# A change to a kernel

A Trainium2 kernel in raw Bass. Each change is traced through the code before it is run; then its result is given, and at the end why.

## The inputs

From the reference program:

~~~python
kernel_name = 'mk_dlrm_tower_d1_rec_r8_7ca2cd'
~~~

The reference program's inputs, by name, type and shape:

~~~text
dense_ctx: float32 [512, 16]
ids: int32 [512, 24]
tbl_0: float32 [1000, 16]
tbl_1: float32 [1000, 16]
tbl_2: float32 [1000, 16]
tbl_3: float32 [1000, 16]
tbl_4: float32 [125000, 16]
tbl_5: float32 [1250, 16]
tbl_6: float32 [1000, 16]
tbl_7: float32 [1000, 16]
tbl_8: float32 [1250, 16]
tbl_9: float32 [1250, 16]
tbl_10: float32 [1000, 16]
tbl_11: float32 [12500, 16]
tbl_12: float32 [12500, 16]
tbl_13: float32 [125000, 16]
tbl_14: float32 [1000, 16]
tbl_15: float32 [1000, 16]
tbl_16: float32 [12500, 16]
tbl_17: float32 [12500, 16]
tbl_18: float32 [1000, 16]
tbl_19: float32 [1000, 16]
tbl_20: float32 [125000, 16]
tbl_21: float32 [12500, 16]
tbl_22: float32 [1250, 16]
tbl_23: float32 [125000, 16]
W_top1: float32 [208, 512]
b_top1: float32 [512]
W_top2: float32 [512, 256]
b_top2: float32 [256]
W_top3: float32 [256, 1]
L0_rec_W0: float32 [576, 64]
L0_rec_W1: float32 [1536, 64]
L0_rec_W2: float32 [1536, 64]
~~~

## The kernel

This version passes the check below.

~~~python
from contextlib import ExitStack
import numpy as np
import concourse.bass as bass
from concourse import mybir
B, F, D = 512, 24, 16
H = 64
SMALL = 4
SIZES = [16] * SMALL + [32] * 14
UNITS = len(SIZES)
STARTS = [sum(SIZES[:u]) for u in range(UNITS)]
LAST = UNITS - 1
SWITCH = 5
WARM = 10
FIRST_STORES = 3
EARLY_STORES = {3: 5, 4: 6, 5: 7, 6: 8}
LATE_STORES = {0: 3, 1: 4, 6: 9, 7: 10, 8: 11, 9: 12, 10: 13, 11: 14, 12: 15, 13: 16, 14: 17}
UB = max(SIZES)
NS = UB // 2 * D
NU = 2 * NS
U, V, I, J = 8, 16, 3, 4
ROW = UB * I * D
BO = 16
BY_V, BY_U = I + 1, I
COLS = B * F // 128
AXB, RXB, X0B = 4, 3, 4
GB = 8
FH = F // 2
GC = (FH + 1) * GB
M1, M2 = 512, 256
Q1, Q2 = M1 // 128, M2 // 128
BODY = STARTS[LAST]
def dlrm_tower(nc, table, ids, dense_t, w0a, w0b, w1, w2, wt1, bt1, wt2, bt2, wt3,
               sel, eye, mask, x0_rows, out):
    f32, i32 = mybir.dt.float32, mybir.dt.int32
    ALU, ACT, AX = mybir.AluOpType, mybir.ActivationFunctionType, mybir.AxisListType
    def products(u, i):
        return I * u + i + 1
    def landed(u, buffers, transfers):
        return 16 * transfers * (u // buffers + 1)
    with ExitStack() as ctx:
        def sb(name, shape, dt=f32):
            return ctx.enter_context(nc.sbuf_tensor(name, shape, dt))
        def psum(name, shape):
            return ctx.enter_context(nc.psum_tensor(name, shape, f32))
        def sem(name):
            return ctx.enter_context(nc.semaphore(name))
        ids_sb = sb("ids_sb", [128, 2, COLS], i32)
        idx_sb = sb("idx_sb", [128, COLS], i32)
        w0a_sb = sb("w0a_sb", [128, I, H])
        w0b_sb = sb("w0b_sb", [128, I, H])
        w0_sb = sb("w0_sb", [128, I, H])
        w1_sb = sb("w1_sb", [128, I, J, H])
        w2_sb = sb("w2_sb", [128, FH, H])
        wt1a_sb = sb("wt1a_sb", [128, M1])
        wt1b_sb = sb("wt1b_sb", [H + D, M1])
        wt2_sb = sb("wt2_sb", [128, Q1, M2])
        wt3_sb = sb("wt3_sb", [128, Q2])
        bt1_sb = sb("bt1_sb", [128, Q1])
        bt2_sb = sb("bt2_sb", [128, Q2])
        sel_sb = sb("sel_sb", [128, 2, 128])
        eye_sb = sb("eye_sb", [128, 128])
        mask_sb = sb("mask_sb", [128, GB])
        emb = sb("emb", [128, COLS, D])
        ax = sb("ax", [128, AXB, ROW])
        rx = sb("rx", [128, RXB, ROW])
        x0i = sb("x0i", [F * UB // GB, X0B, GB * D])
        z1 = sb("z1", [128, 2, I, NU])
        x1_sb = sb("x1_sb", [128, 2, NS])
        z2 = sb("z2", [128, 2, I, J * NU])
        x2_sb = sb("x2_sb", [128, NS])
        x2t = sb("x2t", [128, 2, 128])
        bd = sb("bd", [128, 2, 4, 2, FH + 1, GB])
        g_sb = sb("g_sb", [128, FH + 1, B])
        s1 = sb("s1", [128, B // 2])
        in_a = sb("in_a", [128, B])
        in_b = sb("in_b", [H + D, B])
        h1 = z2[:, 0, 0].rearrange("p (q b) -> p q b", q=Q1)
        h2 = z2[:, 0, 1, 0:Q2 * B].rearrange("p (q b) -> p q b", q=Q2)
        y_sb = sb("y_sb", [1, B])
        ring = psum("ring", [128, 4, 512])
        x1_ps = psum("x1_ps", [128, 512])
        x2_ps = psum("x2_ps", [128, 512])
        ps6 = psum("ps6", [128, 512])
        ps7 = psum("ps7", [128, 512])
        ids_in, mask_in, w0_in, consts_in, w1_in, w_in = (
            sem("ids_in"), sem("mask_in"), sem("w0_in"), sem("consts_in"), sem("w1_in"), sem("w_in"))
        idx_ready = sem("idx_ready")
        gathered = [sem("gathered_%d" % u) for u in range(UNITS)]
        stored = [sem("stored_%d" % u) for u in range(UNITS)]
        ax_in = [sem("ax_in_%d" % b) for b in range(AXB)]
        rx_in = [sem("rx_in_%d" % b) for b in range(RXB)]
        x0i_in = [sem("x0i_in_%d" % b) for b in range(X0B)]
        w0_ready = sem("w0_ready")
        z1_done, l1_done, x1_copied, s1_done = sem("z1_done"), sem("l1_done"), sem("x1_copied"), sem("s1_done")
        rep_done, z2_done, l2_done, x2_copied = sem("rep_done"), sem("z2_done"), sem("l2_done"), sem("x2_copied")
        x0_turned, x2_turned, x2t_copied, bd_done = (
            sem("x0_turned"), sem("x2_turned"), sem("x2t_copied"), sem("bd_done"))
        g_done, g_copied = sem("g_done"), sem("g_copied")
        in_ready_v = sem("in_ready_v")
        z3_done, z3_ready_v, z3_ready_a = sem("z3_done"), sem("z3_ready_v"), sem("z3_ready_a")
        h1_done, h1_ready_v, h1_ready_a = sem("h1_done"), sem("h1_ready_v"), sem("h1_ready_a")
        h2_done, h2_ready_v, h2_ready_a = sem("h2_done"), sem("h2_ready_v"), sem("h2_ready_a")
        y_done, y_ready, y_out = sem("y_done"), sem("y_ready"), sem("y_out")
        block = ctx.enter_context(nc.Block())
        def rows_of(u):
            m = SIZES[u] * D
            return x0_rows[u][0:F * m].rearrange("(f m) -> f m", m=m)
        def store(eng, u):
            n = SIZES[u]
            nb = n // BO
            eng.wait_ge(gathered[u], 16 * I * nb)
            first = STARTS[u] * F // 128
            src = emb[:, first:first + I * nb].rearrange("p (i b) d -> p i (b d)", i=I)
            dst = x0_rows[u][0:F * n * D].rearrange("(i p x) -> p i x", i=I, x=nb * D)
            eng.dma_start(dst, src).then_inc(stored[u], 16)
        @block.sync
        def _(sp):
            def load(u):
                m = SIZES[u] * D
                rows = rows_of(u)
                def by_v(i, first, end):
                    row = 8 * i + first if 8 * i + first < F else 0
                    src = rows[row:row + end - first].rearrange("v (a n) -> v a n", a=1)
                    sp.dma_start(rx[first * U:end * U, u % RXB, i * m:(i + 1) * m],
                                 src.to_broadcast([end - first, U, m])).then_inc(rx_in[u % RXB], 16)
                def by_u(i):
                    src = rows[i * U:(i + 1) * U].rearrange("(a u) n -> a u n", a=1)
                    sp.dma_start(ax[:, u % AXB, i * m:(i + 1) * m],
                                 src.to_broadcast([V, U, m])).then_inc(ax_in[u % AXB], 16)
                sp.wait_ge(stored[u], 16)
                if u >= RXB:
                    sp.wait_ge(z1_done, u - RXB + 1)
                by_v(0, 0, V)
                by_v(1, 0, V)
                by_v(2, 0, U)
                by_v(2, U, V)
                if u >= AXB:
                    sp.wait_ge(z2_done, products(u - AXB, I - 1))
                for i in range(I):
                    by_u(i)
                if u >= X0B:
                    sp.wait_ge(x0_turned, u - X0B + 1)
                k = F * SIZES[u] // GB
                sp.dma_start(x0i[0:k, u % X0B], rows.rearrange("f (q n) -> (f q) n", n=GB * D))\
                    .then_inc(x0i_in[u % X0B], 16)
            sp.dma_start(ids_sb[:], ids).then_inc(ids_in, 16)
            sp.dma_start(w0a_sb[:], w0a).then_inc(w0_in, 16)
            sp.dma_start(w0b_sb[:], w0b).then_inc(w0_in, 16)
            sp.dma_start(mask_sb[:], mask).then_inc(mask_in, 16)
            sp.dma_start(sel_sb[:], sel).then_inc(consts_in, 16)
            sp.dma_start(eye_sb[:], eye).then_inc(consts_in, 16)
            sp.dma_start(w1_sb[:], w1).then_inc(w1_in, 16)
            for u in range(UNITS):
                load(u)
            for dst, src in ((w2_sb, w2), (wt1a_sb, wt1[0:128]), (wt1b_sb, wt1[128:2 * H + H + D]),
                             (wt2_sb, wt2), (wt3_sb, wt3), (bt1_sb, bt1), (bt2_sb, bt2)):
                sp.dma_start(dst[:], src).then_inc(w_in, 16)
            sp.dma_start(in_b[H:H + D], dense_t).then_inc(w_in, 16)
            sp.wait_ge(y_ready, 2)
            sp.dma_start(out, y_sb[:]).then_inc(y_out, 16)
            sp.wait_ge(y_out, 16)
        @block.gpsimd
        def _(pool):
            pool.wait_ge(idx_ready, 1)
            for u in range(UNITS):
                first = STARTS[u] * F // 128
                for g in range(first, first + I * SIZES[u] // 16):
                    nc.gpsimd.indirect_dma_start(
                        out=emb[:, g, :], out_offset=None, in_=table[:, :],
                        in_offset=bass.IndirectOffsetOnAxis(ap=idx_sb[:, g:g + 1], axis=0),
                    ).then_inc(gathered[u], 16)
        @block.vector
        def _(dve):
            def layer1(u):
                n = SIZES[u]
                m = n * I * D
                dve.wait_ge(rx_in[u % RXB], landed(u, RXB, BY_V))
                dve.wait_ge(ax_in[u % AXB], landed(u, AXB, BY_U))
                if u >= 2:
                    dve.wait_ge(l1_done, u - 1)
                nc.vector.tensor_tensor(z1[:, u % 2, :, 0:n * D],
                                        ax[:, u % AXB, 0:m].rearrange("p (i x) -> p i x", i=I),
                                        rx[:, u % RXB, 0:m].rearrange("p (i x) -> p i x", i=I),
                                        ALU.mult).then_inc(z1_done, 1)
            def layer2(u, i):
                n = SIZES[u]
                if i == 0:
                    dve.wait_ge(rep_done, u + 1)
                    if u >= 2:
                        dve.wait_ge(l2_done, u - 1)
                left = ax[:, u % AXB, i * n * D:(i + 1) * n * D].rearrange("p (a s x) -> p a s x", a=1, s=2)
                left = left.to_broadcast([128, J, 2, n // 2 * D])
                right = ring[:].rearrange("p (s h) (j n) -> p (h j) s n", s=2, j=2)
                nc.vector.tensor_tensor(
                    z2[:, u % 2, i, 0:J * n * D].rearrange("p (j s n) -> p j s n", j=J, s=2),
                    right[:, :, :, 0:n // 2 * D], left, ALU.mult).then_inc(z2_done, 1)
            def s1_by_sample(first, end):
                n = SIZES[first]
                at = slice(STARTS[first], STARTS[end - 1] + n)
                half = slice(at.start // 2, at.stop // 2)
                for s in range(2):
                    cp = nc.vector.tensor_copy(
                        in_a[0:H, at].rearrange("p (u s b) -> p u s b", s=2, b=n // 2)[:, :, s],
                        s1[s * H:(s + 1) * H, half].rearrange("p (u b) -> p u b", b=n // 2))
                return cp
            dve.wait_ge(ids_in, 16)
            nc.vector.tensor_tensor(idx_sb[:], ids_sb[:, 0], ids_sb[:, 1], ALU.add).then_inc(idx_ready, 1)
            dve.wait_ge(w0_in, 32)
            nc.vector.tensor_tensor(w0_sb[:], w0a_sb[:], w0b_sb[:], ALU.add).then_inc(w0_ready, 1)
            layer1(0)
            for u in range(UNITS):
                n = SIZES[u]
                layer2(u, 0)
                layer2(u, 1)
                if u <= SWITCH:
                    layer1(u + 1)
                if u == LAST:
                    dve.wait_ge(s1_done, LAST)
                    s1_by_sample(0, SMALL)
                    s1_by_sample(SMALL, LAST)
                layer2(u, 2)
                if SWITCH <= u < LAST - 1:
                    layer1(u + 2)
                dve.wait_ge(x1_copied, u + 1)
                nc.vector.reduce_sum(s1[:, STARTS[u] // 2:(STARTS[u] + n) // 2],
                                     x1_sb[:, u % 2, 0:n // 2 * D].rearrange("p (b d) -> p b d", d=D), AX.X)\
                    .then_inc(s1_done, 1)
            for first, end, units in ((0, BODY, LAST), (BODY, B, UNITS)):
                dve.wait_ge(g_copied, units)
                nc.vector.tensor_copy(in_a[H:2 * H, first:end], g_sb[H:2 * H, FH, first:end]).then_inc(in_ready_v, 1)
                if first == 0:
                    dve.wait_ge(s1_done, UNITS)
                    s1_by_sample(LAST, UNITS)
            dve.wait_ge(z3_done, 1)
            nc.vector.tensor_copy(in_b[0:H, B // 2:B], x2_ps[H:2 * H, 0:B // 2]).then_inc(z3_ready_v, 1)
            for q in range(1, Q1, 2):
                dve.wait_ge(h1_done, q + 1)
                nc.vector.tensor_scalar(h1[:, q], ring[:, q], bt1_sb[:, q:q + 1], 0.0,
                                        ALU.add, ALU.max).then_inc(h1_ready_v, 1)
            dve.wait_ge(h2_done, 2)
            for c in range(2):
                at = slice(c * B // 2, (c + 1) * B // 2)
                nc.vector.tensor_scalar(h2[:, 1, at], x2_ps[:, at], bt2_sb[:, 1:2], 0.0, ALU.add, ALU.max)\
                    .then_inc(h2_ready_v, 1)
            for c, bank in enumerate((ps6, ps7)):
                dve.wait_ge(y_done, c + 1)
                nc.vector.tensor_copy(y_sb[:, c * B // 2:(c + 1) * B // 2], bank[c * H:c * H + 1, 0:B // 2])\
                    .then_inc(y_ready, 1)
        @block.tensor
        def _(pe):
            def main1(u):
                ns = SIZES[u] // 2 * D
                pe.wait_ge(z1_done, u + 1)
                if u >= 1:
                    pe.wait_ge(x1_copied, u)
                for i in range(I):
                    for s in range(2):
                        mm = nc.tensor.matmul(x1_ps[s * H:(s + 1) * H, 0:ns], w0_sb[:, i],
                                              z1[:, u % 2, i, s * ns:(s + 1) * ns], start=(i == 0), stop=(i == I - 1))
                mm.then_inc(l1_done, 1)
            def replicate(u):
                ns = SIZES[u] // 2 * D
                pe.wait_ge(x1_copied, u + 1)
                if u >= 1:
                    pe.wait_ge(z2_done, products(u - 1, I - 1))
                for jj in range(2):
                    for t in range(4):
                        at = slice(t * 32, (t + 1) * 32)
                        mm = nc.tensor.matmul(ring[:, t, jj * NS:jj * NS + ns], sel_sb[at, jj], x1_sb[at, u % 2, 0:ns],
                                              start=True, stop=True)
                mm.then_inc(rep_done, 1)
            def main2(u, i):
                ns = SIZES[u] // 2 * D
                if i == 0 and u >= 1:
                    pe.wait_ge(x2_copied, u)
                pe.wait_ge(z2_done, products(u, i))
                for j in range(J):
                    for s in range(2):
                        at = slice((2 * j + s) * ns, (2 * j + s + 1) * ns)
                        mm = nc.tensor.matmul(x2_ps[s * H:(s + 1) * H, 0:ns], w1_sb[:, i, j], z2[:, u % 2, i, at],
                                              start=(i == 0 and j == 0), stop=(i == I - 1 and j == J - 1))
                if i == I - 1:
                    mm.then_inc(l2_done, 1)
            def x0_by_column(u):
                k = F * SIZES[u] // GB
                pe.wait_ge(x0i_in[u % X0B], landed(u, X0B, 1))
                if u >= 1:
                    pe.wait_ge(bd_done, u)
                nc.tensor.transpose(ps7[:, 4 * GC:4 * GC + k], x0i[0:k, u % X0B], eye_sb[0:k, 0:k])\
                    .then_inc(x0_turned, 1)
            def x2_by_column(u):
                pe.wait_ge(x2_copied, u + 1)
                if u >= 1:
                    pe.wait_ge(x2t_copied, u)
                for g in range(SIZES[u] // 16):
                    tp = nc.tensor.transpose(ps6[:, g * 128:(g + 1) * 128],
                                             x2_sb[:, g * 128:(g + 1) * 128], eye_sb[:])
                tp.then_inc(x2_turned, 1)
            def outer_sums(u):
                groups = SIZES[u] // 16
                pe.wait_ge(bd_done, min(u + 2, UNITS))
                pe.wait_ge(x2t_copied, u + 1)
                if u >= 1:
                    pe.wait_ge(g_copied, u)
                for s in range(2):
                    for g in range(groups):
                        q = s * groups + g
                        for c in range(2):
                            mm = nc.tensor.matmul(ps7[c * H:(c + 1) * H, q * GC:(q + 1) * GC],
                                                  x2t[:, g, s * H:(s + 1) * H],
                                                  bd[:, u % 2, q, c].rearrange("p k b -> p (k b)"),
                                                  start=True, stop=True)
                mm.then_inc(g_done, 1)
            def mlp_in_a(q, first, end):
                nc.tensor.matmul(ring[:, q, first:end], wt1a_sb[:, q * 128:(q + 1) * 128],
                                 in_a[:, first:end], start=(first == 0), stop=False)
            pe.wait_ge(consts_in, 32)
            pe.wait_ge(w0_ready, 1)
            pe.wait_ge(stored[0], 16)
            for k in range(WARM):
                nc.tensor.matmul(ring[:, k % 4, 0:256], eye_sb[:], sel_sb[:].rearrange("p j n -> p (j n)"),
                                 start=True, stop=True)
            main1(0)
            replicate(0)
            pe.wait_ge(w1_in, 16)
            for u in range(UNITS):
                if u >= 1:
                    main2(u - 1, 2)
                if u >= 2:
                    outer_sums(u - 2)
                x0_by_column(u)
                if SWITCH < u < LAST:
                    main1(u + 1)
                main2(u, 0)
                if u >= 1:
                    x2_by_column(u - 1)
                main2(u, 1)
                if u <= SWITCH:
                    main1(u + 1)
                if u < LAST:
                    replicate(u + 1)
            outer_sums(LAST - 1)
            main2(LAST, 2)
            pe.wait_ge(w_in, 16 * 8)
            pe.wait_ge(in_ready_v, 1)
            mlp_in_a(0, 0, BODY)
            mlp_in_a(1, 0, BODY)
            x2_by_column(LAST)
            mlp_in_a(2, 0, BODY)
            outer_sums(LAST)
            mlp_in_a(3, 0, BODY)
            pe.wait_ge(g_copied, UNITS)
            for k in range(FH):
                for c, bank in enumerate((x1_ps, x2_ps)):
                    mm = nc.tensor.matmul(bank[c * H:(c + 1) * H, 0:B // 2], w2_sb[:, k],
                                          g_sb[:, k, c * B // 2:(c + 1) * B // 2],
                                          start=(k == 0), stop=(k == FH - 1))
            mm.then_inc(z3_done, 1)
            pe.wait_ge(in_ready_v, 2)
            for q in range(Q1):
                mlp_in_a(q, BODY, B)
            pe.wait_ge(z3_ready_a, 1)
            pe.wait_ge(z3_ready_v, 1)
            for q in range(Q1):
                nc.tensor.matmul(ring[:, q], wt1b_sb[:, q * 128:(q + 1) * 128], in_b[:], start=False, stop=True)\
                    .then_inc(h1_done, 1)
            for m, bank in enumerate((x1_ps, x2_ps)):
                for q in range(Q1):
                    if m == 0:
                        pe.wait_ge((h1_ready_a, h1_ready_v)[q % 2], q // 2 + 1)
                    mm = nc.tensor.matmul(bank[:], wt2_sb[:, q, m * 128:(m + 1) * 128], h1[:, q],
                                          start=(q == 0), stop=(q == Q1 - 1))
                mm.then_inc(h2_done, 1)
            pe.wait_ge(h2_ready_a, 1)
            for c, bank in enumerate((ps6, ps7)):
                nc.tensor.matmul(bank[c * H:c * H + 1, 0:B // 2], wt3_sb[:, 0:1], h2[:, 0, c * B // 2:(c + 1) * B // 2],
                                 start=True, stop=False)
            for c, bank in enumerate((ps6, ps7)):
                pe.wait_ge(h2_ready_v, c + 1)
                nc.tensor.matmul(bank[c * H:c * H + 1, 0:B // 2], wt3_sb[:, 1:2], h2[:, 1, c * B // 2:(c + 1) * B // 2],
                                 start=False, stop=True).then_inc(y_done, 1)
        @block.scalar
        def _(act):
            def copy(dst, src):
                return nc.scalar.activation(dst, src, ACT.Copy)
            def x1_copy(u):
                ns = SIZES[u] // 2 * D
                act.wait_ge(l1_done, u + 1)
                if u >= 2:
                    act.wait_ge(rep_done, u - 1)
                    act.wait_ge(s1_done, u - 1)
                copy(x1_sb[:, u % 2, 0:ns], x1_ps[:, 0:ns]).then_inc(x1_copied, 1)
            def x2_copy(u):
                ns = SIZES[u] // 2 * D
                act.wait_ge(l2_done, u + 1)
                if u >= 1:
                    act.wait_ge(x2_turned, u)
                copy(x2_sb[:, 0:ns], x2_ps[:, 0:ns]).then_inc(x2_copied, 1)
            def x2t_copy(u):
                act.wait_ge(x2_turned, u + 1)
                if u >= 1:
                    act.wait_ge(g_done, u)
                m = SIZES[u] // 16 * 128
                copy(x2t[:].rearrange("p g c -> p (g c)")[:, 0:m], ps6[:, 0:m]).then_inc(x2t_copied, 1)
            def bd_build(u):
                q = SIZES[u] // GB
                act.wait_ge(x0_turned, u + 1)
                if u >= 2:
                    act.wait_ge(g_done, u - 1)
                src = ps7[:, 4 * GC:4 * GC + F * q].rearrange("p (c k q) -> p q c k", c=2, q=q)
                for b in range(GB):
                    cp = nc.scalar.activation(bd[:, u % 2, 0:q, :, 0:FH, b], src, ACT.Copy, scale=mask_sb[:, b:b + 1])
                cp.then_inc(bd_done, 1)
            def g_copy(u):
                q = SIZES[u] // GB
                act.wait_ge(g_done, u + 1)
                act.wait_ge(x0_turned, min(u + 3, UNITS))
                copy(g_sb[:, :, STARTS[u]:STARTS[u] + SIZES[u]].rearrange("p k (q b) -> p q k b", b=GB),
                     ps7[:, 0:q * GC].rearrange("p (q k b) -> p q k b", q=q, b=GB)).then_inc(g_copied, 1)
            act.wait_ge(mask_in, 16)
            copy(bd[:, :, :, :, FH, :].rearrange("p a q c b -> p (a q c) b"),
                 mask_sb[:].rearrange("p (a b) -> p a b", a=1).to_broadcast([128, 16, GB]))
            for u in range(FIRST_STORES):
                store(act, u)
            x1_copy(0)
            for u in range(UNITS):
                if u >= 1:
                    x2_copy(u - 1)
                if u >= 2:
                    g_copy(u - 2)
                if u in EARLY_STORES:
                    store(act, EARLY_STORES[u])
                if SWITCH < u < LAST:
                    x1_copy(u + 1)
                bd_build(u)
                if u >= 1:
                    x2t_copy(u - 1)
                if u in LATE_STORES:
                    store(act, LATE_STORES[u])
                if u <= SWITCH:
                    x1_copy(u + 1)
            g_copy(LAST - 1)
            x2_copy(LAST)
            x2t_copy(LAST)
            g_copy(LAST)
            act.wait_ge(z3_done, 1)
            copy(in_b[0:H, 0:B // 2], x1_ps[0:H, 0:B // 2]).then_inc(z3_ready_a, 1)
            act.wait_ge(w_in, 16 * 8)
            for q in range(0, Q1, 2):
                act.wait_ge(h1_done, q + 1)
                nc.scalar.activation(h1[:, q], ring[:, q], ACT.Relu, bias=bt1_sb[:, q:q + 1])\
                    .then_inc(h1_ready_a, 1)
            act.wait_ge(h2_done, 1)
            nc.scalar.activation(h2[:, 0], x1_ps[:], ACT.Relu, bias=bt2_sb[:, 0:1]).then_inc(h2_ready_a, 1)
def kernel(**inputs):
    import concourse.bacc as _bacc
    from concourse.bass_utils import run_bass_kernel_spmd as _run
    x = {k: np.asarray(v) for k, v in inputs.items()}
    tables = [x[f"tbl_{f}"] for f in range(F)]
    starts = np.cumsum([0] + [t.shape[0] for t in tables[:-1]]).astype(np.int32)
    ids_g = np.zeros((128, 2, COLS), np.int32)
    for u, n in enumerate(SIZES):
        nb = n // BO
        rows = x["ids"][STARTS[u]:STARTS[u] + n].reshape(BO, nb, I, U)
        first = STARTS[u] * F // 128
        ids_g[:, 0, first:first + I * nb] = rows.transpose(3, 0, 2, 1).reshape(128, I * nb)
        field_starts = np.broadcast_to(starts.reshape(I, U).T[:, None, :, None], (U, BO, I, nb))
        ids_g[:, 1, first:first + I * nb] = field_starts.reshape(128, I * nb)
    w0 = x["L0_rec_W0"].reshape(F, F, H)
    w0a = np.zeros((V, U, I, H), w0.dtype)
    w0b = np.zeros((V, U, I, H), w0.dtype)
    for v in range(V):
        for u in range(U):
            for i in range(I):
                f, h = 8 * i + u, 8 * ((i + v // 8) % I) + v % 8
                w0a[v, u, i] = w0[f, h]
                if v >= 8:
                    w0b[v, u, i] = w0[h, f]
    w1 = x["L0_rec_W1"].reshape(I, U, J, V, H).transpose(3, 1, 0, 2, 4).reshape(128, I, J, H)
    w2 = x["L0_rec_W2"].reshape(2, FH, H, H).transpose(0, 2, 1, 3).reshape(128, FH, H)
    sel = np.zeros((4, 2, V, 2, V, U), np.float32)
    for v in range(V):
        for j in range(2):
            sel[:, j, v, j, v, :] = 1
    mask = np.zeros((128, GB), np.float32)
    for p in range(128):
        mask[p, p // D] = 1
    arrays = {
        "table": np.concatenate(tables, axis=0),
        "ids": ids_g,
        "dense_t": x["dense_ctx"].T,
        "w0a": w0a.reshape(128, I, H), "w0b": w0b.reshape(128, I, H), "w1": w1, "w2": w2,
        "wt1": x["W_top1"], "bt1": x["b_top1"].reshape(Q1, 128).T,
        "wt2": x["W_top2"].reshape(Q1, 128, M2).transpose(1, 0, 2), "bt2": x["b_top2"].reshape(Q2, 128).T,
        "wt3": x["W_top3"].reshape(Q2, 128).T,
        "sel": sel.reshape(128, 2, 128), "eye": np.eye(128, dtype=np.float32), "mask": mask,
    }
    arrays = {k: np.ascontiguousarray(v) for k, v in arrays.items()}
    nc = _bacc.Bacc("TRN2", target_bir_lowering=False, num_devices=1)
    aps = {k: nc.dram_tensor(k, v.shape, mybir.dt.from_np(v.dtype), kind="ExternalInput").ap()
           for k, v in arrays.items()}
    out = nc.dram_tensor("y", (B, 1), mybir.dt.float32, kind="ExternalOutput").ap()
    x0_rows = nc.dram_tensor("x0_rows", (UNITS, F * UB * D), mybir.dt.float32).ap()
    dlrm_tower(nc, x0_rows=x0_rows, out=out.rearrange("b o -> o b"), **aps)
    r = _run(nc, [arrays], core_ids=[0])
    return r.results[0]["y"]
~~~

## The check

Each version is built for the chip and then run in the instruction-level simulator with its race detector on. The run must end, and the outputs must be finite and agree with the reference within bounds. A version can fail by a data race, a semaphore race, a deadlock, NaN or inf, wrong values, a read of memory that it has not written, or a refusal by the build. The simulator fills memory that was never written with NaN and refuses most reads of bytes that still belong to an earlier tile.

## Change 1, to the kernel above

~~~diff
--- before.py
+++ after.py
@@ -4,23 +4,22 @@
 from concourse import mybir
 B, F, D = 512, 24, 16
 H = 64
-SMALL = 4
-SIZES = [16] * SMALL + [32] * 14
+SMALL = 6
+SIZES = [16] * SMALL + [32] * 13
 UNITS = len(SIZES)
 STARTS = [sum(SIZES[:u]) for u in range(UNITS)]
 LAST = UNITS - 1
-SWITCH = 5
+SWITCH = 7
 WARM = 10
 FIRST_STORES = 3
-EARLY_STORES = {3: 5, 4: 6, 5: 7, 6: 8}
-LATE_STORES = {0: 3, 1: 4, 6: 9, 7: 10, 8: 11, 9: 12, 10: 13, 11: 14, 12: 15, 13: 16, 14: 17}
+EARLY_STORES = {0: 3, 1: 4, 3: 6, 4: 7, 7: 10, 8: 11, 9: 12}
+LATE_STORES = {1: 5, 5: 8, 6: 9, 9: 13, 10: 14, 11: 15, 12: 16, 13: 17, 14: 18}
 UB = max(SIZES)
 NS = UB // 2 * D
 NU = 2 * NS
 U, V, I, J = 8, 16, 3, 4
 ROW = UB * I * D
 BO = 16
-BY_V, BY_U = I + 1, I
 COLS = B * F // 128
 AXB, RXB, X0B = 4, 3, 4
 GB = 8
@@ -104,36 +103,34 @@
         block = ctx.enter_context(nc.Block())
         def rows_of(u):
             m = SIZES[u] * D
-            return x0_rows[u][0:F * m].rearrange("(f m) -> f m", m=m)
+            return x0_rows[u][0:(F + U) * m].rearrange("(f m) -> f m", m=m)
         def store(eng, u):
             n = SIZES[u]
             nb = n // BO
             eng.wait_ge(gathered[u], 16 * I * nb)
             first = STARTS[u] * F // 128
             src = emb[:, first:first + I * nb].rearrange("p (i b) d -> p i (b d)", i=I)
-            dst = x0_rows[u][0:F * n * D].rearrange("(i p x) -> p i x", i=I, x=nb * D)
-            eng.dma_start(dst, src).then_inc(stored[u], 16)
+            dst = x0_rows[u][0:(F + U) * n * D].rearrange("(i p x) -> p i x", i=I + 1, x=nb * D)
+            eng.dma_start(dst[:, 0:I], src).then_inc(stored[u], 16)
+            eng.dma_start(dst[:, I], src[:, 0]).then_inc(stored[u], 16)
         @block.sync
         def _(sp):
             def load(u):
                 m = SIZES[u] * D
                 rows = rows_of(u)
-                def by_v(i, first, end):
-                    row = 8 * i + first if 8 * i + first < F else 0
-                    src = rows[row:row + end - first].rearrange("v (a n) -> v a n", a=1)
-                    sp.dma_start(rx[first * U:end * U, u % RXB, i * m:(i + 1) * m],
-                                 src.to_broadcast([end - first, U, m])).then_inc(rx_in[u % RXB], 16)
+                def by_v(i):
+                    src = rows[i * U:i * U + V].rearrange("v (a n) -> v a n", a=1)
+                    sp.dma_start(rx[:, u % RXB, i * m:(i + 1) * m],
+                                 src.to_broadcast([V, U, m])).then_inc(rx_in[u % RXB], 16)
                 def by_u(i):
                     src = rows[i * U:(i + 1) * U].rearrange("(a u) n -> a u n", a=1)
                     sp.dma_start(ax[:, u % AXB, i * m:(i + 1) * m],
                                  src.to_broadcast([V, U, m])).then_inc(ax_in[u % AXB], 16)
-                sp.wait_ge(stored[u], 16)
+                sp.wait_ge(stored[u], 32)
                 if u >= RXB:
                     sp.wait_ge(z1_done, u - RXB + 1)
-                by_v(0, 0, V)
-                by_v(1, 0, V)
-                by_v(2, 0, U)
-                by_v(2, U, V)
+                for i in range(I):
+                    by_v(i)
                 if u >= AXB:
                     sp.wait_ge(z2_done, products(u - AXB, I - 1))
                 for i in range(I):
@@ -141,7 +138,7 @@
                 if u >= X0B:
                     sp.wait_ge(x0_turned, u - X0B + 1)
                 k = F * SIZES[u] // GB
-                sp.dma_start(x0i[0:k, u % X0B], rows.rearrange("f (q n) -> (f q) n", n=GB * D))\
+                sp.dma_start(x0i[0:k, u % X0B], rows[0:F].rearrange("f (q n) -> (f q) n", n=GB * D))\
                     .then_inc(x0i_in[u % X0B], 16)
             sp.dma_start(ids_sb[:], ids).then_inc(ids_in, 16)
             sp.dma_start(w0a_sb[:], w0a).then_inc(w0_in, 16)
@@ -174,8 +171,8 @@
             def layer1(u):
                 n = SIZES[u]
                 m = n * I * D
-                dve.wait_ge(rx_in[u % RXB], landed(u, RXB, BY_V))
-                dve.wait_ge(ax_in[u % AXB], landed(u, AXB, BY_U))
+                dve.wait_ge(rx_in[u % RXB], landed(u, RXB, I))
+                dve.wait_ge(ax_in[u % AXB], landed(u, AXB, I))
                 if u >= 2:
                     dve.wait_ge(l1_done, u - 1)
                 nc.vector.tensor_tensor(z1[:, u % 2, :, 0:n * D],
@@ -286,6 +283,8 @@
                 pe.wait_ge(x0i_in[u % X0B], landed(u, X0B, 1))
                 if u >= 1:
                     pe.wait_ge(bd_done, u)
+                if u >= 2:
+                    pe.wait_ge(g_copied, u - 1)
                 nc.tensor.transpose(ps7[:, 4 * GC:4 * GC + k], x0i[0:k, u % X0B], eye_sb[0:k, 0:k])\
                     .then_inc(x0_turned, 1)
             def x2_by_column(u):
@@ -316,7 +315,7 @@
                                  in_a[:, first:end], start=(first == 0), stop=False)
             pe.wait_ge(consts_in, 32)
             pe.wait_ge(w0_ready, 1)
-            pe.wait_ge(stored[0], 16)
+            pe.wait_ge(stored[0], 32)
             for k in range(WARM):
                 nc.tensor.matmul(ring[:, k % 4, 0:256], eye_sb[:], sel_sb[:].rearrange("p j n -> p (j n)"),
                                  start=True, stop=True)
@@ -326,18 +325,21 @@
             for u in range(UNITS):
                 if u >= 1:
                     main2(u - 1, 2)
-                if u >= 2:
-                    outer_sums(u - 2)
-                x0_by_column(u)
                 if SWITCH < u < LAST:
                     main1(u + 1)
                 main2(u, 0)
-                if u >= 1:
+                if u >= 2:
+                    outer_sums(u - 2)
+                if u == LAST:
                     x2_by_column(u - 1)
+                    x0_by_column(u)
                 main2(u, 1)
                 if u <= SWITCH:
                     main1(u + 1)
                 if u < LAST:
+                    if u >= 1:
+                        x2_by_column(u - 1)
+                    x0_by_column(u)
                     replicate(u + 1)
             outer_sums(LAST - 1)
             main2(LAST, 2)
@@ -414,7 +416,6 @@
             def g_copy(u):
                 q = SIZES[u] // GB
                 act.wait_ge(g_done, u + 1)
-                act.wait_ge(x0_turned, min(u + 3, UNITS))
                 copy(g_sb[:, :, STARTS[u]:STARTS[u] + SIZES[u]].rearrange("p k (q b) -> p q k b", b=GB),
                      ps7[:, 0:q * GC].rearrange("p (q k b) -> p q k b", q=q, b=GB)).then_inc(g_copied, 1)
             act.wait_ge(mask_in, 16)
@@ -426,19 +427,19 @@
             for u in range(UNITS):
                 if u >= 1:
                     x2_copy(u - 1)
-                if u >= 2:
-                    g_copy(u - 2)
                 if u in EARLY_STORES:
                     store(act, EARLY_STORES[u])
                 if SWITCH < u < LAST:
                     x1_copy(u + 1)
-                bd_build(u)
+                if u >= 2:
+                    g_copy(u - 2)
+                if u <= SWITCH:
+                    x1_copy(u + 1)
                 if u >= 1:
                     x2t_copy(u - 1)
                 if u in LATE_STORES:
                     store(act, LATE_STORES[u])
-                if u <= SWITCH:
-                    x1_copy(u + 1)
+                bd_build(u)
             g_copy(LAST - 1)
             x2_copy(LAST)
             x2t_copy(LAST)
@@ -500,7 +501,7 @@
     aps = {k: nc.dram_tensor(k, v.shape, mybir.dt.from_np(v.dtype), kind="ExternalInput").ap()
            for k, v in arrays.items()}
     out = nc.dram_tensor("y", (B, 1), mybir.dt.float32, kind="ExternalOutput").ap()
-    x0_rows = nc.dram_tensor("x0_rows", (UNITS, F * UB * D), mybir.dt.float32).ap()
+    x0_rows = nc.dram_tensor("x0_rows", (UNITS, (F + U) * UB * D), mybir.dt.float32).ap()
     dlrm_tower(nc, x0_rows=x0_rows, out=out.rearrange("b o -> o b"), **aps)
     r = _run(nc, [arrays], core_ids=[0])
     return r.results[0]["y"]
~~~

### Trace

1. Hunks in order.
   - Constants: `SMALL = 6`, thirteen 32s, `SWITCH = 7`, new store tables, `BY_V`/`BY_U` gone.
   - `rows_of`, `store`: x0_rows has F+U = 32 rows per unit; two DMAs add to `stored[u]`.
   - `load`: three `by_v` DMAs, wait 32, x0i from `rows[0:F]`.
   - `layer1`: `landed(u, RXB, I)`, `landed(u, AXB, I)`.
   - `x0_by_column`: new wait `g_copied, u - 1`.
   - Warm-up: `stored[0], 32`.
   - PE loop: outer_sums, x2_by_column, x0_by_column moved.
   - `g_copy`: its x0_turned wait removed.
   - ACT loop: g_copy, x1_copy, bd_build reordered.
   - DRAM tensor enlarged.

2. Sizes. 6*16 + 13*32 = 512, UNITS = 19, LAST = 18, BODY = 96 + 12*32 = 480. Index columns run 3 per small unit and 6 per large one: 18 + 78 = 96 = COLS. `s1_by_sample(0, 6)` covers 0:96 as 6 units of 2x8, and `s1_by_sample(6, 18)` covers 96:480 as 12 units of 2x16; the halves 0:48 and 48:240 match. Tile shapes depend on UB, still 32, so SBUF and PSUM do not grow. Semaphores gain two and number 84.

3. Is every unit stored once? First 0,1,2; EARLY gives 3,4,6,7,10,11,12; LATE gives 5,8,9,13..18. All 19 appear once. Each must be issued before its layer1 is needed: store 5 is in ACT trip 1 and layer1(5) in DVE trip 4; store 10 in trip 7 and layer1(10) at the end of DVE trip 8; store 12 in trip 9 against trip 10; store 18 in trip 14 against trip 16. Gathers carry no wait beyond idx_ready, so a store cannot block for ever.

4. Store layout. `"(i p x) -> p i x"` with i = 4, x = nb*16 gives p = 32*n*16/(4*nb*16) = 128. Block i holds fields 8i..8i+7, and block 3, rows 24..31, takes `src[:, 0]`, fields 0..7. Shapes are [128, nb*16] on both sides. `by_v(2)` reads rows 16..31, all written; row 24+k is field k. The host weights use `h = 8 * ((i + v // 8) % I) + v % 8`, which for i = 2, v >= 8 is 0..7. Values agree with the old split.

5. DMA counts. `stored[u]` totals 32 from two DMAs, and SP and PE both wait for 32, so no partial sum passes. rx_in gets 3*16 = 48 per load, and landed(u, 3, 3) = 48*(u//3+1). Load u+3 waits `z1_done` u+1, which follows layer1(u)'s wait, so later increments cannot meet it. ax_in remains three per load. A leftover user of BY_V? Only layer1 used it, and it is changed.

6. ps7, the place at risk: the transpose T writes columns 416:512 (4*104 + 96 = 512), outer sums O write 0:416, and ACT reads with bd_build B and g_copy G. One bank, so disjoint columns do not help; the Trainium skill's PSUM page says two engines on the same bank and quadrant at once collide.
   - G no longer waits for x0_turned. Can T(u) write while G(u-2) reads? The order in trip u is now O(u-2), later T(u), and T has `pe.wait_ge(g_copied, u - 1)`: G(u-2) finished.
   - Can O(u-1) write during B(u)? O(u-1) waits bd_done u+1, so B(u) is complete.
   - Can O(u-2) write during B(u-1)? It waits bd_done u. It also waits g_copied u-2, so G(u-3) is over.
   - T(1) waits bd_done 1; no G exists by then.
   - End: T(18) waits g_copied 17, that is G(16). O(17) waits bd_done min(19,19), that is B(18). O(18) waits g_copied 18. The y matmuls follow the g_copied 19 wait.
   The removed wait is therefore replaced for every trip.

7. Deadlock, trips 0 to 2.
   - Trip 0: PE main2(0,0), main2(0,1), main1(1), T(0), replicate(1). ACT store 3, x1_copy(1) on l1_done 2, B(0) on x0_turned 1. main1(1) and T(0) need neither of those ACT results.
   - Trip 1: PE main2(0,2) gives l2_done 1, ACT x2_copy(0), PE main2(1,0), main2(1,1), main1(2), X(0) (x2_by_column), T(1) on bd_done 1, replicate(2) on x1_copied 3. ACT runs x1_copy(2), x2t_copy(0), B(1). s1_done 1 comes from the end of DVE trip 0, on x1_copied 1.
   - Trip 2: O(0) needs bd_done 2 and x2t_copied 1, both from ACT trip 1. ACT G(0) follows O(0), then x1_copy(3) after main1(3). T(2) needs g_copied 1, already supplied. x2t_copy(1) waits X(1), which precedes T(2). B(2) waits T(2). No circle.

8. The switch, trips 7 and 8. DVE trip 7 does layer1(8), layer2(7,2), layer1(9), the last on l1_done 8 = main1(7). PE trip 8 does main2(7,2), then main1(9) on z1_done 10 and x1_copied 9, the latter from ACT trip 7. ACT trip 8 x1_copy(9) needs rep_done 8 and s1_done 8, both produced by trip 7. G(6) then follows O(6), which PE issues after main2(8,0); that needs x2_copied 8, ahead of x1_copy on ACT. This orders cleanly.

9. Last trips. Trip 17: main1(18) needs z1_done 19 from DVE trip 16; load 18 needs z1_done 16 and z2_done products(14,2), earlier. T(17) waits g_copied 16, G(15) of the same ACT trip. Trip 18: O(16), X(17) on x2_copied 18, T(18) on G(16), main2(18,1). ACT has x2_copy(17), G(16), x2t_copy(17), B(18) in that order. Afterwards O(17), main2(18,2); the ACT tail G(17), x2_copy(18), x2t_copy(18), G(18) meets X(18) and O(18). in_ready_v 1 needs g_copied 18, G(17), before PE's X(18). It ends.

10. Moved reads. x2t is single: x2t_copy(u-1) waits g_done u-1, so O(u-2) has read it. x2_sb: x2_copy(u-1) waits x2_turned u-1. ps6: X(u-1) waits x2t_copied u-1. bd slots: B(u) waits g_done u-1, so O(u-2) is done. x1_sb keeps its rep_done and s1_done waits. x0i slot u%4 keeps x0_turned.

11. LAST is now even, so its z2 slot is 0, which h1 and h2 alias. Does h1 overwrite z2 that main2(18) still reads? h1 writers wait `h1_done`, raised by matmuls after main2(18,2) on PE; the TensorE page states matmuls complete in program order. h2 follows `h2_done`. DVE's earlier z2 writes are behind z2_done, which PE awaited. That holds.

12. MLP banks: `mlp_in_a(q, 0, 480)` starts and clears the bank's bits, columns 480:512 come with start=False onto clear bits and overwrite. All ring reads by layer2(18,2) precede through main2(LAST,2)'s z2_done wait.

13. Weighing: no fault was found. The riskiest access is T(u) into ps7 beside g_copy(u-2), closed by `pe.wait_ge(g_copied, u - 1)`; the next is the h1 alias, closed by h1_done. The forecast is that the version passes.

Verdict before the run: it passes the check (chance of passing: 91 in 100).

### Result

The version passed the check. It also gave the right result on a Trainium2 chip.

## Why change 1 passed

A near version failed with a semaphore race:

~~~text
SemaphoreRace: PE (I-800) waits for semaphore $126 stored_0 >= 16, which can be met by Activation (I-2074) (incremented it to 16) and also by Activation (I-2075) (incremented it to 32): on hardware the wait may pass after either.
~~~

From that version to this one:

~~~diff
--- before.py
+++ after.py
@@ -316,5 +316,5 @@
             pe.wait_ge(consts_in, 32)
             pe.wait_ge(w0_ready, 1)
-            pe.wait_ge(stored[0], 16)
+            pe.wait_ge(stored[0], 32)
             for k in range(WARM):
                 nc.tensor.matmul(ring[:, k % 4, 0:256], eye_sb[:], sel_sb[:].rearrange("p j n -> p (j n)"),
~~~

`store` now issues two DMAs from Activation, each `.then_inc(stored[u], 16)`, so `stored[0]` ends at 32. The near version left `pe.wait_ge(stored[0], 16)` on PE. The message names that wait on stored_0 and the two Activation increments, to 16 and to 32, either of which can meet it. This version's `pe.wait_ge(stored[0], 32)` and SP's `sp.wait_ge(stored[u], 32)` need both. The kernel before the change had one DMA per unit, so 16 was the full count.

The rule comes from the message. The Trainium skill's DMA page agrees: two DMAs in flight on one semaphore can fill a lower count between them. On PE the wait only paces the warm-up matmuls, which read `eye_sb` and `sel_sb`; data reaches PE through later waits. So likely no value would have been harmed on a chip (not run).

The other exposed place is bank `ps7`. The change drops `act.wait_ge(x0_turned, min(u + 3, UNITS))`. The transpose of unit u now stands behind `pe.wait_ge(g_copied, u - 1)`, so the copy for u-2 has left the bank. The transpose of u-1 is issued before `outer_sums(u - 2)` on PE, where matmuls complete in program order, and `g_copy` waits on that sum's `g_done`.

The trace in hindsight. Step 5 decided the semaphore question: 2 x 16 = 32 on `stored[u]`, with SP and PE both waiting for 32. Step 6 decided the bank question through `g_copied`. Recounted: 84 semaphores, 96 index columns, ps7 columns 416 + 96 = 512, `g_copied` 17 meaning the copy of unit 16, and all 19 units stored once. Step 6 leaves unsaid why the transpose of u-1 cannot meet `g_copy(u - 2)`; PE order and `g_done` close it. The pass, and the right result on the chip, agree with the traced absence of deadlock in steps 7 to 9 and with the h1 alias on z2 slot 0 in step 11. No step rested on left-out lines.

To carry over. When one DMA that signals a semaphore is split into two, check that every wait on that semaphore, on every engine and including waits that only pace work, asks for the new full count, unless the increment it leaves out is ordered after the wait or after the increments it counts. When a wait on one side of a shared PSUM bank is removed, find what now orders each pair, on either side.
